# A change to a kernel

A Trainium2 kernel in Tile. Each change is traced through the code before it is run; then its result is given, and at the end why.

## The inputs

From the reference program:

~~~python
kernel_name = 'mk_seq_postln_d4_jaxref_r8_2ce64b'
~~~

The reference program's inputs, by name, type and shape:

~~~text
L0_attn_query: float32 [1, 2048, 128]
L0_attn_Wq: float32 [128, 128]
L0_attn_bq: float32 [128]
L0_attn_Wk: float32 [128, 128]
L0_attn_bk: float32 [128]
L0_attn_Wv: float32 [128, 128]
L0_attn_bv: float32 [128]
L0_attn_Wo: float32 [128, 128]
L0_attn_bo: float32 [128]
L0_ffn_router_w: float32 [8, 128]
L0_ffn_router_b: float32 [8]
L0_ffn_w1: float32 [8, 1024, 128]
L0_ffn_b1: float32 [8, 1024]
L0_ffn_w2: float32 [8, 128, 512]
L0_ffn_b2: float32 [8, 128]
L1_attn_Wq: float32 [128, 128]
L1_attn_bq: float32 [128]
L1_attn_Wk: float32 [128, 128]
L1_attn_bk: float32 [128]
L1_attn_Wv: float32 [128, 128]
L1_attn_bv: float32 [128]
L1_attn_Wo: float32 [128, 128]
L1_attn_bo: float32 [128]
L1_attn_decay_param: float32 []
L1_ffn_w1_w: float32 [512, 128]
L1_ffn_w1_s: float32 [512]
L1_ffn_w2_w: float32 [512, 128]
L1_ffn_w2_s: float32 [512]
L1_ffn_h1_w: float32 [512, 512]
L1_ffn_h1_s: float32 [512]
L1_ffn_h2_w: float32 [512, 512]
L1_ffn_h2_s: float32 [512]
L1_ffn_w3_w: float32 [128, 512]
L1_ffn_w3_s: float32 [128]
L2_attn_W_in: float32 [128, 256]
L2_attn_conv_x_w: float32 [4, 1, 128]
L2_attn_conv_x_b: float32 [128]
L2_attn_conv_z_w: float32 [4, 1, 128]
L2_attn_conv_z_b: float32 [128]
L2_attn_W_xdbl: float32 [128, 96]
L2_attn_W_dt: float32 [64, 128]
L2_attn_inv_dt: float32 [128]
L2_attn_D: float32 [128]
L2_attn_W_out: float32 [256, 128]
L2_attn_b_out: float32 [128]
L2_ffn_wqkv: float32 [2, 128, 1536]
L2_ffn_q_scale: float32 [2, 64]
L2_ffn_k_scale: float32 [2, 64]
L2_ffn_wo: float32 [2, 512, 128]
L2_ffn_ln_g: float32 [2, 128]
L2_ffn_ln_b: float32 [2, 128]
L2_ffn_w1: float32 [2, 128, 682]
L2_ffn_b1: float32 [2, 682]
L2_ffn_w2: float32 [2, 341, 128]
L2_ffn_b2: float32 [2, 128]
L3_attn_scaling: float32 [64]
L3_attn_qkv_w: float32 [1536, 128]
L3_attn_qkv_b: float32 [1536]
L3_attn_o_w: float32 [128, 1024]
L3_attn_o_b: float32 [128]
L3_ffn_w1_w: float32 [512, 128]
L3_ffn_w1_s: float32 [512]
L3_ffn_w2_w: float32 [512, 128]
L3_ffn_w2_s: float32 [512]
L3_ffn_h1_w: float32 [512, 512]
L3_ffn_h1_s: float32 [512]
L3_ffn_h2_w: float32 [512, 512]
L3_ffn_h2_s: float32 [512]
L3_ffn_w3_w: float32 [128, 512]
L3_ffn_w3_s: float32 [128]
~~~

## The kernel

This version passes the check below. Parts that the changes do not touch are left out, as marked.

~~~python
from contextlib import ExitStack
import numpy as np
import concourse.bass as bass
from concourse import mybir
from concourse._compat import with_exitstack
F32 = mybir.dt.float32
AF = mybir.ActivationFunctionType
ALU = mybir.AluOpType
AX = mybir.AxisListType
PSUM = bass.MemoryType.PSUM
MAIN = {mybir.EngineType.PE, mybir.EngineType.DVE, mybir.EngineType.Activation, mybir.EngineType.Pool}
NT = 2048
D = 128
TB = 512
NB = NT // TB
NTILE = NT // 128
HID = 341
NEG = -1e30
ALL = ("l0a", "l0f", "l1a", "l1f", "l2a", "l2f", "l3a", "l3f")
def _widths(items):
    at, n = {}, 0
    for name, w in items:
        at[name] = (n, n + w)
        n += w
    return at, n
VEC, NVEC = _widths(
    [("l0a_bo", 1), ("l1a_bq", 1), ("l1a_bk", 1), ("l1a_bo", 1)]
    + [(f"{f}_{s}", 1 if s == "w3" else 4) for f in ("l1f", "l3f") for s in ("w1", "w2", "h1", "h2", "w3")]
    + [("l2a_cxb", 1), ("l2a_czb", 1), ("l2a_inv", 1), ("l2a_D", 1), ("l2a_bo", 1)]
    + [(f"l2f{i}_{s}", w) for i in (0, 1) for s, w in (("lg", 1), ("lb", 1), ("b1a", 3), ("b1g", 3), ("b2", 1))]
    + [("l3a_sc", 1), ("l3a_bq", 8), ("l3a_bk", 4), ("l3a_bo", 1)]
)
ROW, NROW = _widths(
    [("l0a_b", 384), ("l0f_rb", 8), ("l1a_b", 256), ("l1a_p", 1), ("l2f0_qk", 256), ("l2f1_qk", 256), ("l3a_bv", 256)]
    + [("l2a_cw", 1024)]
)
CON, NCON = _widths(
    [("ident", 128), ("head", 16), ("sin", 16), ("cos", 16), ("lag", 128), ("past", 128), ("pos", 128), ("left", 1)]
    + [("band", 128), ("band0", 128), ("iota", 8)]
    + [("spread", 512), ("gather", 128), ("state", 1)]
)
FFW = 2 * 512 + 2 * 2048 + 512
# ... lines 43 to 49 stand in the diff
    def put(name, a):
        lo, hi = CON[name]
        c[: a.shape[0], lo:hi] = a.reshape(a.shape[0], -1)
    p = np.arange(128)
    put("ident", np.eye(128))
    put("head", p[:, None] // 8 == np.arange(16)[None])
    idx = np.float32(np.pi / 2) * np.arange(1, NT + 1, dtype=np.float32) / np.float32(NT)
    put("sin", np.sin(idx).reshape(NTILE, 128).T)
    put("cos", np.cos(idx).reshape(NTILE, 128).T)
    put("lag", np.maximum(p[None] - 1 - p[:, None], 0))
    put("past", p[:, None] < p[None])
    put("pos", np.broadcast_to(p[None], (128, 128)))
    put("left", 127 - p[:, None])
    j, row = np.arange(128)[None], p[:, None] % 64
    inside = (j >= row) & (j <= row + 64)
    put("band", np.where(inside, 0, NEG))
    put("band0", np.where(inside & ((j >= 64) | (p[:, None] >= 64)), 0, NEG))
    put("iota", np.broadcast_to(np.arange(8)[None], (128, 8)))
    eight = 8 * np.arange(4)[None, :, None]
    put("spread", (p % 32)[:, None, None] == eight + (p % 8)[None, None])
    put("gather", np.arange(32)[None, None] == eight + (p % 8)[:, None, None])
    put("state", -(p // 8 + 1.0))
# ... lines 72 to 74 left out
    t = np.arange(NT, dtype=f)
    freqs = t[:, None] * inv_freq[None]
    base = (half + f(0.4 * 64)) / f(1.4 * 64)
    power = (t - f(NT // 2)) / f(32)
    scale = base[None] ** power[:, None]
    cos, sin = np.cos(freqs), np.sin(freqs)
    rows = []
    for s in (scale, f(1) / scale):
        rows.append(np.concatenate([cos * s, cos * s], 1))
    for s in (scale, f(1) / scale):
        rows.append(np.concatenate([-sin * s, sin * s], 1))
    rot = np.stack(rows, 1).astype(f)
    rot = rot.reshape(NTILE, 128, 256).transpose(1, 0, 2).reshape(128, NTILE * 256)
    return c, np.ascontiguousarray(rot)
def _cols(v, n):
    v = np.asarray(v).reshape(-1)
    out = np.zeros(n * 128, v.dtype)
    out[: v.size] = v
    return out.reshape(n, 128).T
def _chunks(w):
    w = np.asarray(w)
    k = -(-w.shape[0] // 128)
    out = np.zeros((k * 128, w.shape[1]), w.dtype)
    out[: w.shape[0]] = w
    return out.reshape(k, 128, -1).transpose(1, 0, 2).reshape(128, -1)
def _lay_out(i):
    i = {k: np.asarray(v) for k, v in i.items()}
    con, rot = _tables()
    out = {"xT": i["L0_attn_query"].reshape(NT, D).T, "con": con, "rot": rot}
    cat = lambda *a: np.concatenate(a, axis=1)
    for n, a in (("l0a", "L0_attn"), ("l1a", "L1_attn")):
        out[f"w_{n}"] = cat(*(i[f"{a}_W{s}"] for s in "qkvo"))
    out["w_rt"] = i["L0_ffn_router_w"].T
    m1 = i["L0_ffn_w1"].transpose(2, 0, 1)
    m2 = i["L0_ffn_w2"].transpose(0, 2, 1).reshape(8, 4, 128, 128).transpose(2, 0, 1, 3).reshape(128, 8, 512)
    out["w_ex"] = np.concatenate([m1, m2], axis=2).reshape(128, -1)
    out["b_ex"] = np.concatenate([i["L0_ffn_b1"], i["L0_ffn_b2"]], axis=1).reshape(72, 128)
    for n, a in (("l1f", "L1_ffn"), ("l3f", "L3_ffn")):
        out[f"w_{n}"] = cat(*(_chunks(i[f"{a}_{w}_w"].T) for w in ("w1", "w2", "h1", "h2", "w3")))
    dt = np.zeros((128, 128), np.float32)
    dt[:64] = i["L2_attn_W_dt"]
    out["w_l2a"] = cat(i["L2_attn_W_in"], i["L2_attn_W_xdbl"], _chunks(i["L2_attn_W_out"]), dt)
    for n in (0, 1):
# ... lines 118 to 124 stand in the diff
        vec[:, lo:hi] = _cols(v, hi - lo)
    put("l0a_bo", i["L0_attn_bo"])
    for s in ("bq", "bk", "bo"):
        put(f"l1a_{s}", i[f"L1_attn_{s}"])
    for n, a in (("l1f", "L1_ffn"), ("l3f", "L3_ffn")):
        for s in ("w1", "w2", "h1", "h2", "w3"):
            put(f"{n}_{s}", i[f"{a}_{s}_s"])
    for s in "xz":
        put(f"l2a_c{s}b", i[f"L2_attn_conv_{s}_b"])
    put("l2a_inv", i["L2_attn_inv_dt"])
    put("l2a_D", i["L2_attn_D"])
    put("l2a_bo", i["L2_attn_b_out"])
    for n in (0, 1):
        put(f"l2f{n}_lg", i["L2_ffn_ln_g"][n])
        put(f"l2f{n}_lb", i["L2_ffn_ln_b"][n])
        put(f"l2f{n}_b1a", i["L2_ffn_b1"][n][:HID])
        put(f"l2f{n}_b1g", i["L2_ffn_b1"][n][HID:])
        put(f"l2f{n}_b2", i["L2_ffn_b2"][n])
    put("l3a_sc", np.concatenate([i["L3_attn_scaling"]] * 2))
    put("l3a_bq", i["L3_attn_qkv_b"][:1024])
    bk = i["L3_attn_qkv_b"][1024:1280].reshape(4, 64)
    put("l3a_bk", np.concatenate([bk, bk], 1))
    put("l3a_bo", i["L3_attn_o_b"])
    out["vec"] = vec
    row = np.zeros((1, NROW), np.float32)
    def put_row(name, *vs):
        lo, hi = ROW[name]
        row[0, lo:hi] = np.concatenate([np.asarray(v).reshape(-1) for v in vs])
    put_row("l0a_b", i["L0_attn_bq"], i["L0_attn_bk"], i["L0_attn_bv"])
    put_row("l0f_rb", i["L0_ffn_router_b"])
    put_row("l1a_b", i["L1_attn_bk"], i["L1_attn_bv"])
    put_row("l1a_p", i["L1_attn_decay_param"])
    for n in (0, 1):
        q, k = i["L2_ffn_q_scale"][n], i["L2_ffn_k_scale"][n]
        put_row(f"l2f{n}_qk", q, k, q[32:], q[:32], k[32:], k[:32])
    put_row("l3a_bv", i["L3_attn_qkv_b"][1280:])
    put_row("l2a_cw", np.concatenate([i[f"L2_attn_conv_{s}_w"].reshape(4, 128) for s in "xz"], 1))
# ... lines 162 to 168 stand in the diff
            self.coming += {"l0f": [], "l2f": ["w_l2f0", "w_l2f1"]}.get(s, [f"w_{s}"])
        pool = lambda n, b, **k: ctx.enter_context(tc.tile_pool(name=n, bufs=b, **k))
        self.const = pool("const", 1)
# ... lines 172 to 185 stand in the diff
    def tile(self, pool, shape, tag, bufs=None):
        return pool.tile(shape, F32, tag=tag, name=tag, bufs=bufs)
    def c(self, name):
        lo, hi = CON[name]
        return self.con[:, lo:hi]
    def v(self, name, k=0, rows=128):
        lo = VEC[name][0] + k
        return self.vec[:rows, lo : lo + 1]
    def r(self, name):
        lo, hi = ROW[name]
        return self.row[:, lo:hi]
# ... lines 197 to 203 stand in the diff
        self.load_ahead()
        return self.loaded.pop(name)
    def new_x(self):
        return self.tile(self.xs, [128, NT], "xT")
    def normed(self, r):
        return self.normed_rows(self.turned_rows(r))
    def turned_rows(self, r):
        tp = self.tile(self.ps_t, [128, 4, 128], "tp")
        for j in range(4):
            self.nc.tensor.transpose(tp[:, j, :], r[:, j * 128 : (j + 1) * 128], self.ident)
        return tp
    def normed_rows(self, tp):
        ln = self.moments(tp)
        self.root(ln)
        return self.scaled(tp, ln)
    def moments(self, tp):
        nc = self.nc
        st = self.tile(self.ln, [128, 4, 6], "ln_st")
        mv = self.tile(self.ln, [128, 4, 2], "ln_mv")
        for j in range(4):
            nc.vector.bn_stats(st[:, j, :], tp[:, j, :])
        for j in range(4):
            nc.vector.bn_aggr(mv[:, j, :], st[:, j, :])
        return mv, self.tile(self.ln, [128, 4], "ln_rs")
    def root(self, ln):
        nc = self.nc
        mv, rs = ln
        nc.gpsimd.tensor_scalar(rs, mv[:, :, 1], 1e-5, None, ALU.add)
        nc.gpsimd.tensor_tensor(rs, rs, self.mhalf, ALU.pow)
    def scaled(self, tp, ln):
        mv, rs = ln
        xn = self.tile(self.ln, [128, 4, 128], "ln_xn")
        for j in range(4):
            self.nc.vector.tensor_scalar(
                xn[:, j, :], tp[:, j, :], mv[:, j, 0:1], rs[:, j : j + 1], ALU.subtract, ALU.mult
            )
        return xn
    def flipped(self, xn):
        tp = self.tile(self.ps_t, [128, 4, 128], "tp")
        for j in range(4):
            self.nc.tensor.transpose(tp[:, j, :], xn[:, j, :], self.ident)
        return tp.rearrange("p a b -> p (a b)")
    def finish(self, r, b, x_new):
        self.put(self.normed(r), b, x_new)
    def put(self, xn, b, x_new):
        if x_new is None:
            self.nc.sync.dma_start(
                out=self.out[b * TB : (b + 1) * TB, :].rearrange("(a p) d -> p a d", p=128), in_=xn
            )
        else:
            self.nc.scalar.copy(x_new[:, b * TB : (b + 1) * TB], self.flipped(xn))
    def softplus(self, out, x, t1, t2):
        nc = self.nc
        nc.scalar.activation(t1, x, AF.Abs)
        nc.scalar.activation(t1, t1, AF.Exp, scale=-1.0)
        nc.scalar.activation(t2, t1, AF.Ln, bias=1.0)
        nc.vector.scalar_tensor_tensor(t2, x, 0.0, t2, ALU.max, ALU.add)
# ... lines 261 to 263 left out
    def l0a(self, xT, x_new):
        nc, tc = self.nc, self.tc
        w = self.weights("w_l0a")
        with (
            tc.tile_pool(name="l0a", bufs=2) as sb,
            tc.tile_pool(name="l0a1", bufs=1) as one,
            tc.tile_pool(name="l0a_p", bufs=2, space=PSUM) as ps,
            tc.tile_pool(name="l0a_p1", bufs=1, space=PSUM) as ps1,
        ):
            qT = self.tile(one, [128, 2, NT], "qT")
            kv = [self.tile(ps1, [128, 258], f"kv{i}") for i in (0, 1)]
            for b in range(NB):
# ... lines 276 to 285 left out
                wide = lambda x: x.unsqueeze(3).to_broadcast([128, 4, 32, 8])
# ... lines 287 to 305 left out
                tp = self.tile(self.ps_t, [128, 4, 128], "tp")
# ... lines 307 to 325 left out
                tp = self.tile(self.ps_t, [128, 4, 128], "tp")
# ... lines 327 to 362 left out
    def load_experts(self, pool):
        nc, g = self.nc, self.g
        BF = mybir.dt.bfloat16
# ... lines 366 to 375 left out
        self.dram = self.ctx.enter_context(self.tc.tile_pool(name="dram", bufs=1, space=bass.MemoryType.DRAM))
        rows = self.dram.tile([3, 72, 128], BF, tag="b_rows", name="b_rows")
# ... lines 378 to 388 left out
    def l0f(self, xT, x_new):
# ... lines 390 to 392 left out
        with (
            tc.tile_pool(name="l0f", bufs=2) as sb,
            tc.tile_pool(name="l0f1", bufs=1) as one,
            tc.tile_pool(name="l0f_h", bufs=2, space=PSUM) as psh,
            tc.tile_pool(name="l0f_a", bufs=2, space=PSUM) as psa,
        ):
# ... lines 399 to 403 left out
            pos = self.c("pos")
# ... lines 405 to 431 left out
                tp = self.tile(self.ps_t, [128, 4, 128], "tp")
# ... lines 433 to 440 left out
            wide = lambda x: x.unsqueeze(2).to_broadcast([128, NTILE, 8])
# ... lines 442 to 445 left out
            for i in (0, 1):
                m = small([128, NTILE], f"top{i}")
                nc.vector.tensor_reduce(m, lg, AX.X, ALU.max)
                at = small([128, NTILE, 8], "at")
# ... lines 450 to 462 left out
            both = self.tile(one, [128, NTILE, 8], "both")
# ... lines 464 to 523 left out
            slot, row = parts
# ... lines 525 to 545 left out
            xg_of, xt_of, h_of, a_of, e_of = {}, {}, {}, {}, {}
# ... lines 547 to 552 left out
            def turn(n):
                tp = self.tile(self.ps_t, [128, 4, 128], "tp")
                nc.tensor.transpose(tp[:, 0, :], xg_of.pop(n), self.ident)
                xt = self.tile(sb, [128, 128], "xt")
                nc.scalar.copy(xt, tp[:, 0, :])
                xt_of[n] = xt
# ... lines 559 to 584 left out
            def result(n):
# ... lines 586 to 589 left out
                at = self.tile(sb, [128, 4, 128], "aT")
                nc.vector.tensor_copy(at, tp)
                y = self.tile(self.ps_t, [128, 4, 128], "tp")
# ... lines 593 to 637 left out
    def l1a(self, xT, x_new):
        nc, tc = self.nc, self.tc
        w = self.weights("w_l1a")
        with (
            tc.tile_pool(name="l1a", bufs=2) as sb,
            tc.tile_pool(name="l1a1", bufs=1) as one,
            tc.tile_pool(name="l1a_p", bufs=3, space=PSUM) as ps,
            tc.tile_pool(name="l1a_p1", bufs=1, space=PSUM) as ps1,
        ):
# ... lines 647 to 666 left out
            for b in range(NB):
# ... lines 668 to 670 left out
                qT = self.tile(sb, [128, 4, 128], "qT")
# ... lines 672 to 678 left out
                kT = self.tile(sb, [128, 512], "kT")
# ... lines 680 to 698 left out
                for j in range(4):
# ... lines 700 to 710 left out
                    new = self.tile(sb, [128, 128], "mem")
# ... lines 712 to 716 left out
                oT = self.tile(sb, [128, 512], "oT")
# ... lines 718 to 723 left out
    def ternary(self, name, xT, x_new):
# ... lines 725 to 729 left out
        with (
            tc.tile_pool(name=name, bufs=2) as sb,
            tc.tile_pool(name=f"{name}_p", bufs=6, space=PSUM) as ps,
# ... lines 733 to 766 left out
    def l2a(self, xT, x_new):
# ... lines 768 to 773 left out
        with (
            tc.tile_pool(name="l2a", bufs=2) as sb,
            tc.tile_pool(name="l2a1", bufs=1) as one,
            tc.tile_pool(name="l2a_p", bufs=1, space=PSUM) as ps,
        ):
# ... lines 779 to 781 left out
            wb = self.tile(one, [128, 2, 16, 8], "wb")
# ... lines 783 to 789 left out
            def conv(b, i, got):
                p = self.tile(self.ps_t, [128, 512], "tp")
                for k in (1, 0, 2, 3):
                    lo = max(0, 1 - k) if b == 0 else 0
                    hi = min(512, 513 - k) if b == NB - 1 else 512
                    at = b * TB + k - 1
# ... lines 796 to 816 left out
                p = self.tile(self.ps_t, [128, 512], "tp")
# ... lines 818 to 822 left out
                p = self.tile(self.ps_t, [128, 512], "tp")
# ... lines 824 to 842 left out
                    p = self.tile(self.ps_t, [128, 512], "tp")
# ... lines 844 to 866 left out
                p = self.tile(self.ps_t, [128, 512], "tp")
# ... lines 868 to 893 left out
            pairs = [(a, j) for j in range(4) for a in (0, 2)]
# ... lines 895 to 966 left out
    def l2f(self, x0T, x_new):
        nc, tc = self.nc, self.tc
        BF = mybir.dt.bfloat16
        w0 = self.weights("w_l2f0")
        ws = [w0, self.loaded.pop("w_l2f1")]
        T = 2 * NTILE
        with (
            tc.tile_pool(name="l2f", bufs=2) as sb,
            tc.tile_pool(name="l2f1", bufs=1) as one,
            tc.tile_pool(name="l2f_p2", bufs=3, space=PSUM) as ps2,
        ):
# ... lines 978 to 993 left out
            h_of, qk_of, sq_of, rn_of, v_of, vo_of, q_of, k_of = {}, {}, {}, {}, {}, {}, {}, {}
            e_of, et_of, o_of, x1_of, h2_of, xn_of, hn_of, f_of, r_of = {}, {}, {}, {}, {}, {}, {}, {}, {}
            rot_of, late = {}, []
# ... lines 997 to 1012 left out
            def normed_late(n, b, r):
                tp = self.turned_rows(r)
                ln = self.moments(tp)
                self.root(ln)
                def scaled():
                    xn_of[n, b] = self.scaled(tp, ln)
                late.append(scaled)
            def project(t):
# ... lines 1021 to 1042 left out
                wide = lambda a: a.unsqueeze(2).to_broadcast([128, 2, 8, a.shape[2]])
# ... lines 1044 to 1051 left out
                p = self.tile(self.ps_t, [128, 512], "tp")
# ... lines 1053 to 1079 left out
            def turn(t):
                tp = self.tile(ps2, [128, 8, 128], "p2")
                qkf = qk_of.pop(t)
                for c in range(8):
                    nc.tensor.transpose(tp[:, c, :], qkf[:, c * 128 : (c + 1) * 128], self.ident)
                qT = self.tile(sb, [128, 4, 128], "qT")
                kT = self.tile(sb, [128, 4, 192], "kT", bufs=3)
                nc.scalar.copy(qT, tp[:, 0:4])
                nc.scalar.copy(kT[:, :, 64:192], tp[:, 4:8])
                if t % NTILE == 0:
                    nc.gpsimd.memset(kT[:, :, 0:64], 0.0)
                else:
                    nc.gpsimd.tensor_copy(kT[:, :, 0:64], k_of[t - 1][:, :, 128:192])
                q_of[t], k_of[t] = qT, kT
            def probs(t):
                s = self.tile(ps2, [128, 2, 4, 128], "p2")
                qT, kT = q_of.pop(t), k_of[t]
# ... lines 1097 to 1122 left out
            def exponentials(t):
                nc.scalar.activation(e_of[t], e_of[t], AF.Exp)
            def quotients(t):
                e = e_of[t]
                den = self.tile(sb, [128, 2, 4], "den")
# ... lines 1128 to 1130 left out
            def turn_probs(t):
# ... lines 1132 to 1136 left out
                et = self.tile(sb, [128, 2, 4, 128], "et")
                nc.scalar.copy(et, tp)
                et_of[t] = et
            def mixed(t):
                n, i = divmod(t, NTILE)
                b, j = divmod(i, 4)
                if j == 0:
                    o_of[n, b] = self.tile(sb, [128, 4, TB], "oT")
                et, vs = et_of.pop(t), (vo_of.pop(t), v_of[t])
                po = self.tile(self.ps_t, [128, 4, 128], "tp")
                for c in range(4):
                    for half in (0, 1):
                        m = slice(64 * half, 64 * half + 64)
                        for r in (0, 1):
                            h = 2 * c + r
                            nc.tensor.matmul(
                                po[64 * r : 64 * r + 64, c, m],
                                lhsT=vs[half][:, h * 64 : (h + 1) * 64],
                                rhs=et[:, r, c, m],
                                start=True,
                                stop=True,
                            )
                nc.scalar.copy(o_of[n, b][:, :, j * 128 : (j + 1) * 128], po)
            def ff1(n, b):
                w, cols = ws[n], slice(b * TB, (b + 1) * TB)
                wo = w[:, 1536:2048].rearrange("p (k m) -> p k m", k=4)
                oT = o_of.pop((n, b))
                y = self.tile(self.ps_t, [128, 512], "tp")
# ... lines 1165 to 1189 left out
            def ff4(n, b, cs):
                w1 = ws[n][:, 2048 : 2048 + 2 * HID]
                hn = hn_of[n, b]
                if 0 in cs:
                    f_of[n, b] = self.tile(sb, [128, 3, 512], "f", bufs=1)
                f = f_of[n, b]
                for c in cs:
                    m = min(128, HID - c * 128)
                    p = self.tile(ps2, [128, 1024], "p2")
                    for i in (0, 1):
                        at = i * HID + c * 128
# ... lines 1201 to 1213 left out
            def ff5(n, b):
                w2 = ws[n][:, 2048 + 2 * HID : L2FW].rearrange("p (k m) -> p k m", k=3)
                cols = slice(b * TB, (b + 1) * TB)
                f, x1 = f_of.pop((n, b)), x1_of[n, b]
                y = self.tile(self.ps_t, [128, 512], "tp")
# ... lines 1219 to 1221 left out
                if n == 0:
                    nc.vector.scalar_tensor_tensor(x2[:, cols], y, self.v("l2f0_b2"), x1, ALU.add, ALU.add)
                    if b == NB - 1:
                        self.load_ahead()
                else:
                    r = self.tile(sb, [128, TB], "r", bufs=1)
                    nc.vector.scalar_tensor_tensor(r, y, self.v("l2f1_b2"), x1, ALU.add, ALU.add)
                    nc.gpsimd.tensor_add(r, r, x0T[:, cols])
                    r_of[n, b] = r
            def ff6(n, b):
                if n == 1:
                    normed_late(n, b, r_of.pop((n, b)))
            def ff7(n, b):
                if n == 1:
                    self.put(xn_of.pop((n, b)), b, x_new)
            pieces = (ff1, ff2, ff3, ff4a, None, ff4c, ff5, ff6, ff7)
            def forward(tick):
                for k, piece in reversed(list(enumerate(pieces))):
                    vb, rest = divmod(tick - 8 - k, 4)
                    if piece and rest == 0 and 0 <= vb < T // 4:
                        piece(*divmod(vb, NB))
            rotation(0)
            shifted(0, 0)
            with self.tc.manual_schedule(engines=MAIN - {mybir.EngineType.Pool}):
                for tick in range(T + 13):
                    due = lambda lag: 0 <= tick - lag < T
# ... lines 1248 to 1251 left out
                    if due(5):
                        mixed(tick - 5)
                    forward(tick)
                    if due(4):
                        turn_probs(tick - 4)
                    if due(2):
                        turn(tick - 2)
                    if due(3):
                        exponentials(tick - 3)
                    if due(0):
                        norms(tick)
                    if due(3):
                        quotients(tick - 3)
                    while late:
                        late.pop(0)()
                    if due(0):
                        normalized(tick)
# ... lines 1269 to 1281 stand in the diff
            small = self.tile(one, [128, 2], "small")
            self.softplus(scale, self.v("l3a_sc"), small[:, 0:1], small[:, 1:2])
# ... lines 1284 to 1387 stand in the diff
                f = rec_of[k]
                nc.scalar.activation(f, f, AF.Exp)
# ... lines 1390 to 1462 stand in the diff
        nc.sync.dma_start(out=x[:, b * TB : (b + 1) * TB], in_=g["xT"][:, b * TB : (b + 1) * TB])
    net.load_ahead()
    experts = ExitStack()
    if "l0f" in stages:
        net.load_experts(experts.enter_context(tc.tile_pool(name="experts", bufs=1)))
    steps = {
        "l0a": net.l0a,
        "l0f": net.l0f,
        "l1a": net.l1a,
        "l1f": lambda a, b: net.ternary("l1f", a, b),
        "l2a": net.l2a,
        "l2f": net.l2f,
        "l3a": net.l3a,
        "l3f": lambda a, b: net.ternary("l3f", a, b),
    }
    banks = None
    for s in stages:
        x_new = None if s == stages[-1] else net.new_x()
        n = 1 if s == "l3a" else 2
        if n != banks:
            if banks:
                shared.close()
            shared = ExitStack()
            net.ps_t = shared.enter_context(tc.tile_pool(name=f"ps_t{len(net.coming)}", bufs=n, space=PSUM))
            banks = n
# ... lines 1488 to 1493 stand in the diff
    import concourse.bacc as bacc
    import concourse.tile as tile
    nc = bacc.Bacc("TRN2", target_bir_lowering=False, num_devices=1)
    g = {
        k: nc.dram_tensor(f"in_{k}_dram", a.shape, mybir.dt.from_np(a.dtype), kind="ExternalInput").ap()
        for k, a in arrays.items()
    }
    out = nc.dram_tensor("out_0_dram", (NT, D), F32, kind="ExternalOutput").ap()
    with tile.TileContext(nc) as tc:
        _program(tc, g, out, stages)
    return nc
def kernel(**inputs):
    from concourse.bass_utils import run_bass_kernel_spmd as run
    arrays = _lay_out(inputs)
    nc = _build(arrays)
    r = run(nc, [{f"in_{k}_dram": a for k, a in arrays.items()}], core_ids=[0])
    return r.results[0]["out_0_dram"].reshape(1, NT, D)
~~~

## The check

Each version is built for the chip and then run in the instruction-level simulator with its race detector on. The run must end, and the outputs must be finite and agree with the reference within bounds. A version can fail by a data race, a semaphore race, a deadlock, NaN or inf, wrong values, a read of memory that it has not written, or a refusal by the build. The simulator fills memory that was never written with NaN and refuses most reads of bytes that still belong to an earlier tile. Tile gives a tile its slot at its first write; tiles of one tag take their slots in the order in which the code first writes them, while other ready work may be reordered; a deadlock over slots is found when the kernel is built. The race detector takes semaphore waits and drains, with what follows from them, as order. Queue order serves between TensorE's matmuls and transposes, except in the row-tile case below; on another engine it does not order a compute instruction's write after an earlier compute instruction's read, whatever the distance. It also counts as data races, when nothing orders them, two engines on one PSUM bank and 32-partition quadrant, reads included; two matmuls from different row tiles of one tiling mode into one bank and quadrant; and two Pool instructions in which different Q7 cores both read or both write the same 16 partitions, the cores being counted from each operand's start partition. A wait on an engine's compute instruction covers its earlier compute instructions. Most reads of SBUF or PSUM bytes last written under another tensor's name are refused, padding included.

## Change 1, to the kernel above

~~~diff
--- before.py
+++ after.py
@@ -43,7 +43,11 @@
 L2FW = 1536 + 512 + 2 * HID + 384
 WIDTHS = {
     "w_l0a": 512, "w_l1a": 512, "w_l1f": FFW, "w_l2a": 736,
-    "w_l2f0": L2FW, "w_l2f1": L2FW, "w_l3a": 2560, "w_l3f": FFW,
+    "w_l2f0": L2FW, "w_l2f1": L2FW, "w_l3a": 3072, "w_l3f": FFW,
+}
+SLOTS = {
+    "w_l0a": "wb", "w_l1a": "ws", "w_l1f": "wb", "w_l2a": "ws", "w_l2f0": "wb", "w_l2f1": "ws", "w_l3a": "ws",
+    "w_l3f": "wb",
 }
 def _tables():
     c = np.zeros((128, NCON), np.float32)
@@ -118,7 +122,9 @@
         out[f"w_l2f{n}"] = cat(
             i["L2_ffn_wqkv"][n], _chunks(i["L2_ffn_wo"][n]), i["L2_ffn_w1"][n], _chunks(i["L2_ffn_w2"][n])
         )
-    out["w_l3a"] = cat(i["L3_attn_qkv_w"].T, _chunks(i["L3_attn_o_w"].T))
+    wo = np.asarray(i["L3_attn_o_w"]).T.reshape(16, 64, 128)
+    heads = [4 * g + h for g in range(4) for h in (0, 2)] + [4 * g + h for g in range(4) for h in (1, 1, 3, 3)]
+    out["w_l3a"] = cat(i["L3_attn_qkv_w"].T, _chunks(wo[heads].reshape(-1, 128)))
     vec = np.zeros((128, NVEC), np.float32)
     def put(name, v):
         lo, hi = VEC[name]
@@ -162,7 +168,7 @@
     out["row"] = row
     return {k: np.ascontiguousarray(v) for k, v in out.items()}
 class _Net:
-    def __init__(self, ctx, tc, g, out, stages):
+    def __init__(self, ctx, tc, g, out, stages, rows_ctx):
         self.ctx, self.tc, self.nc, self.g, self.out = ctx, tc, tc.nc, g, out
         self.loaded, self.coming = {}, []
         for s in stages:
@@ -172,14 +178,17 @@
         self.wts = pool("wts", 1)
         self.xs = pool("xs", 2)
         self.ln = pool("ln", 2)
+        rows = rows_ctx.enter_context(tc.tile_pool(name="rows", bufs=1))
         self.ps_t = None
         nc = self.nc
         self.con = self.tile(self.const, [128, NCON], "con")
         nc.scalar.dma_start(out=self.con, in_=g["con"])
         self.vec = self.tile(self.const, [128, NVEC], "vec")
         nc.scalar.dma_start(out=self.vec, in_=g["vec"])
-        self.row = self.tile(self.const, [128, NROW], "row")
+        self.row = self.tile(rows, [128, NROW], "row")
         nc.scalar.dma_start(out=self.row, in_=g["row"].to_broadcast([128, NROW]))
+        self.bv = self.tile(self.const, [128, 256], "bv")
+        nc.gpsimd.tensor_copy(self.bv, self.r("l3a_bv"))
         self.mhalf = self.tile(self.const, [128, 4], "mhalf")
         nc.vector.memset(self.mhalf, -0.5)
         self.ident = self.c("ident")
@@ -197,7 +206,7 @@
     def load_ahead(self):
         if self.coming:
             name = self.coming.pop(0)
-            w = self.tile(self.wts, [128, WIDTHS[name]], f"w{len(self.coming) % 2}")
+            w = self.tile(self.wts, [128, WIDTHS[name]], SLOTS[name])
             self.nc.sync.dma_start(out=w, in_=self.g[name])
             self.loaded[name] = w
     def weights(self, name):
@@ -1269,13 +1278,13 @@
     def l3a(self, xT, x_new):
         nc, tc = self.nc, self.tc
         w = self.weights("w_l3a")
-        wo = w[:, 1536:2560].rearrange("p (k m) -> p k m", k=8)
+        wo = w[:, 1536:3072].rearrange("p (k m) -> p k m", k=12)
         rows = (slice(0, 64), slice(64, 128))
         with (
             tc.tile_pool(name="l3a", bufs=2) as sb,
             tc.tile_pool(name="l3a1", bufs=1) as one,
-            tc.tile_pool(name="l3a_s", bufs=2, space=PSUM) as ps,
-            tc.tile_pool(name="l3a_t", bufs=1, space=PSUM) as pst,
+            tc.tile_pool(name="l3a_d", bufs=2, space=bass.MemoryType.DRAM) as dram,
+            tc.tile_pool(name="l3a_s", bufs=3, space=PSUM) as ps,
             tc.tile_pool(name="l3a_o", bufs=1, space=PSUM) as pso,
         ):
             scale = self.tile(one, [128, 1], "scale")
@@ -1284,104 +1293,112 @@
             nc.vector.tensor_scalar(scale, scale, float(np.float32(1.442695041) / np.float32(8.0)), None, ALU.mult)
             bqs = self.tile(one, [128, 8], "bqs")
             nc.vector.tensor_scalar(bqs, self.vec[:, VEC["l3a_bq"][0] : VEC["l3a_bq"][1]], scale, None, ALU.mult)
-            kT = self.tile(one, [128, 4, NT // 2], "kT")
+            kT = self.tile(one, [128, 4, NT], "kT")
             v = self.tile(one, [128, NTILE, 256], "v")
-            for b in (0, 1):
+            chunks = kT.rearrange("p g (j m k) -> p g j m k", m=NB, k=32)
+            for b in range(NB):
                 for g in range(4):
                     p = self.tile(ps, [128, 2, 512], "s")[:, 0, :]
-                    for h, r in enumerate(rows):
-                        at = (b + 2 * h) * TB
+                    for r in rows:
                         nc.tensor.matmul(
                             p[r, :],
                             lhsT=w[:, 1024 + g * 64 : 1088 + g * 64],
-                            rhs=xT[:, at : at + TB],
+                            rhs=xT[:, b * TB : (b + 1) * TB],
                             start=True,
                             stop=True,
                         )
-                    nc.scalar.activation(
-                        kT[:, g, b * TB : (b + 1) * TB], p, AF.Identity, bias=self.v("l3a_bk", g)
-                    )
-            for t in range(NTILE):
+                    to = chunks[:, g, :, b, :]
+                    at = p.rearrange("p (j k) -> p j k", k=32)
+                    if g % 2:
+                        nc.vector.tensor_scalar(to, at, self.v("l3a_bk", g), None, ALU.add)
+                    else:
+                        nc.scalar.activation(to, at, AF.Identity, bias=self.v("l3a_bk", g))
+            oA = self.tile(one, [128, 4, 512], "oA")
+            oB = self.tile(one, [128, 8, 512], "oB")
+            xp = oA.rearrange("p c t -> p (c t)")
+            for b in range(NB):
+                nc.gpsimd.tensor_copy(
+                    xp.rearrange("p (j m k) -> p j m k", m=NB, k=32)[:, :, b, :],
+                    xT[:, b * TB : (b + 1) * TB].rearrange("p (j k) -> p j k", k=32),
+                )
+            for j in range(NTILE):
                 p = self.tile(ps, [128, 2, 512], "s")[:, 0, :]
                 nc.tensor.matmul(
-                    p[:, 0:256], lhsT=xT[:, t * 128 : (t + 1) * 128], rhs=w[:, 1280:1536], start=True, stop=True
+                    p[:, 0:256], lhsT=xp[:, 128 * j : 128 * j + 128], rhs=w[:, 1280:1536], start=True, stop=True
                 )
-                nc.vector.tensor_add(v[:, t, :], p[:, 0:256], self.r("l3a_bv"))
-            groups = [(b, g, t) for b in range(NB) for g in range(4) for t in range(4)]
-            n = 4 * len(groups)
-            q_of, nm_of, den_of, e_of, et_of, po_of, pos_of, rec_of, on_of, oT_of = ({} for _ in range(10))
-            def queries(b, c):
-                p = self.tile(self.ps_t, [128, 512], "tp")
+                nc.vector.tensor_add(v[:, j, :], p[:, 0:256], self.bv)
+            groups = [(b, t, g) for b in range(NB) for t in range(4) for g in range(4)]
+            n = 2 * len(groups)
+            q_of, nm_of, den_of, e_of, et_of, po_of, pos_of, rec_of, ot_of, oT_of = ({} for _ in range(10))
+            st_of, f_of, eb_of, etb_of, pob_of, r_of = ({} for _ in range(6))
+            def queries(s):
+                b, t, g = groups[s // 2]
+                c = 2 * g + s % 2
+                at = b * TB + t * 128
+                p = self.tile(self.ps_t, [128, 512], "tp")[:, 0:128]
                 nc.tensor.matmul(
-                    p, lhsT=w[:, c * 128 : (c + 1) * 128], rhs=xT[:, b * TB : (b + 1) * TB], start=True, stop=True
+                    p, lhsT=w[:, c * 128 : (c + 1) * 128], rhs=xT[:, at : at + 128], start=True, stop=True
                 )
-                q = self.tile(sb, [128, 512], "qT", bufs=4)
-                nc.scalar.activation(q, p, AF.Identity, bias=bqs[:, c : c + 1], scale=scale)
-                qx = self.tile(sb, [128, 512], "qx", bufs=4)
+                q = self.tile(sb, [128, 128], "qT", bufs=5)
+                nc.gpsimd.tensor_scalar(q, p, scale, bqs[:, c : c + 1], ALU.mult, ALU.add)
+                qx = self.tile(sb, [128, 128], "qx", bufs=5)
                 nc.sync.dma_start(out=qx[64:128, :], in_=q[0:64, :])
                 nc.sync.dma_start(out=qx[0:64, :], in_=q[64:128, :])
-                q_of[b, 2 * c] = (q, qx)
-                q_of[b, 2 * c + 1] = (qx, q)
-            def scores(u, c):
-                k, h = divmod(u, 4)
-                b, g, t = groups[k]
+                q_of[s] = (q, qx)
+            def scores_a(s, c):
+                k, h = divmod(s, 2)
+                g = groups[k][2]
                 if h == 0 and c == 0:
-                    nm_of[k] = self.tile(sb, [128, 4, 2], "nm", bufs=3)
-                    den_of[k] = self.tile(sb, [128, 4, 2], "den", bufs=3)
+                    nm_of[k] = self.tile(sb, [128, 2, 2], "nm", bufs=3)
+                    den_of[k] = self.tile(sb, [128, 2, 2], "den", bufs=3)
                 p = self.tile(ps, [128, 2, 512], "s")
                 for i, r in enumerate(rows):
+                    at = (2 * c + i) * 512
                     nc.tensor.matmul(
-                        p[:, i, :],
-                        lhsT=q_of[b, 4 * g + h][i][r, t * 128 : (t + 1) * 128],
-                        rhs=kT[r, g, c * 512 : (c + 1) * 512],
-                        start=True,
-                        stop=True,
+                        p[:, i, :], lhsT=q_of[s][i][r, :], rhs=kT[r, g, at : at + 512], start=True, stop=True
                     )
                 p = p.rearrange("p h k -> p (h k)")
                 nc.vector.tensor_reduce(nm_of[k][:, h, c : c + 1], p, AX.X, ALU.max, negate=True)
-                return p
-            def exponentials(u, c, p):
-                k, h = divmod(u, 4)
-                e = self.tile(sb, [128, 1024], f"e{c}")
+                e_of[s, c] = p
+            def exponentials_a(s, c):
+                k, h = divmod(s, 2)
+                e = self.tile(sb, [128, 1024], "e", bufs=3)
                 nc.scalar.activation(
-                    e, p, AF.Exp, bias=nm_of[k][:, h, c : c + 1], accum_out=den_of[k][:, h, c : c + 1]
+                    e, e_of[s, c], AF.Exp, bias=nm_of[k][:, h, c : c + 1], accum_out=den_of[k][:, h, c : c + 1]
                 )
-                e_of[u, c] = e
-            def turn(u, c):
-                e = e_of.pop((u, c))
-                tp = [self.tile(pst, [128, 8, 64], f"t{i}") for i in (0, 1)]
+                e_of[s, c] = e
+            def turn_a(s, c):
+                e = e_of.pop((s, c))
+                tp = self.tile(ps, [128, 2, 512], "s").rearrange("p i (j q) -> p i j q", j=8)
                 for j in range(8):
                     for i, r in enumerate(rows):
-                        nc.tensor.transpose(tp[i][:, j, :], e[r, j * 128 : (j + 1) * 128], self.ident[r, r])
-                et = self.tile(sb, [128, 2, 8, 64], f"et{c}")
-                nc.vector.tensor_copy(et[:, 0], tp[0])
-                nc.scalar.copy(et[:, 1], tp[1])
-                et_of[u, c] = et
-            def mixed(u):
-                k, h = divmod(u, 4)
-                g = groups[k][1]
-                if h == 0:
-                    po_of[k] = self.tile(pso, [128, 4, 128], "po")
-                ets = [et_of.pop((u, c)) for c in (0, 1)]
+                        nc.tensor.transpose(tp[:, i, j, :], e[r, j * 128 : (j + 1) * 128], self.ident[r, r])
+                et = self.tile(sb, [128, 2, 8, 64], f"et{c}", bufs=2 - c)
+                nc.scalar.copy(et, tp)
+                et_of[s, c] = et
+            def mixed_a(s):
+                k, h = divmod(s, 2)
+                g = groups[k][2]
+                po = self.tile(pso, [128, 128], "poa")
+                ets = [et_of.pop((s, c)) for c in (0, 1)]
                 for j in range(8):
                     for c, r in enumerate(rows):
-                        t = j // 4 * 8 + c * 4 + j % 4
                         nc.tensor.matmul(
-                            po_of[k][r, h, :].rearrange("p (i q) -> p i q", i=2),
-                            lhsT=v[:, t, g * 64 : (g + 1) * 64],
+                            po[r, :].rearrange("p (i q) -> p i q", i=2),
+                            lhsT=v[:, 8 * c + j, g * 64 : (g + 1) * 64],
                             rhs=ets[c][:, :, j, :],
                             start=j == 0,
                             stop=j == 7,
                         )
-                if h == 3:
-                    pos_of[k] = self.tile(sb, [128, 4, 128], "pos")
-                    nc.scalar.copy(pos_of[k], po_of.pop(k))
-            wide = lambda x: x.unsqueeze(2).to_broadcast([128, 4, 2])
+                if h == 0:
+                    pos_of[k] = self.tile(sb, [128, 2, 128], "pos")
+                nc.gpsimd.tensor_copy(pos_of[k][:, h, :], po)
+            wide = lambda x: x.unsqueeze(2).to_broadcast([128, 2, 2])
             def factors1(k):
                 nm = nm_of.pop(k)
-                m = self.tile(sb, [128, 4], "m4")
+                m = self.tile(sb, [128, 2], "m2")
                 nc.vector.tensor_reduce(m, nm, AX.X, ALU.min)
-                f = self.tile(sb, [128, 4, 2], "f8")
+                f = self.tile(sb, [128, 2, 2], "f4")
                 nc.gpsimd.tensor_sub(f, wide(m), nm)
                 rec_of[k] = f
             def factors2(k):
@@ -1390,73 +1407,199 @@
                 nc.gpsimd.tensor_mul(den_of[k], den_of[k], f)
             def factors3(k):
                 f = rec_of[k]
-                m = self.tile(sb, [128, 4], "s4")
+                m = self.tile(sb, [128, 2], "s2")
                 nc.vector.tensor_reduce(m, den_of.pop(k), AX.X, ALU.add)
                 nc.vector.reciprocal(m, m)
                 nc.gpsimd.tensor_mul(f, f, wide(m))
             def divided(k):
-                tp = self.tile(self.ps_t, [128, 4, 128], "tp")
+                tp = self.tile(self.ps_t, [128, 4, 128], "tp")[:, 0:2]
                 pos = pos_of.pop(k)
-                for h in range(4):
+                for h in range(2):
                     nc.tensor.transpose(tp[:, h, :], pos[:, h, :], self.ident)
-                ot = self.tile(sb, [128, 4, 2, 64], "ot")
+                ot_of[k] = tp
+            def divided2(k):
+                ot = self.tile(sb, [128, 2, 2, 64], "ot")
                 nc.vector.tensor_mul(
                     ot.rearrange("p h c d -> p (h c) d"),
-                    tp.rearrange("p h (c d) -> p (h c) d", c=2),
-                    rec_of.pop(k).rearrange("p h c -> p (h c)").unsqueeze(2).to_broadcast([128, 8, 64]),
+                    ot_of[k].rearrange("p h (c d) -> p (h c) d", c=2),
+                    rec_of.pop(k).rearrange("p h c -> p (h c)").unsqueeze(2).to_broadcast([128, 4, 64]),
                 )
-                on = self.tile(sb, [128, 4, 64], "on")
+                on = self.tile(sb, [128, 2, 64], "on")
                 nc.gpsimd.tensor_add(on, ot[:, :, 0, :], ot[:, :, 1, :])
-                on_of[k] = on
+                ot_of[k] = on
             def turned(k):
-                b, g, t = groups[k]
-                if g == 0 and t == 0:
-                    oT_of[b] = self.tile(one, [128, 8, 512], "oT", bufs=2)
-                tp = self.tile(self.ps_t, [128, 4, 128], "tp")
-                on = on_of.pop(k).rearrange("p h d -> p (h d)")
+                b, t, g = groups[k]
+                tp = self.tile(self.ps_t, [128, 4, 128], "tp")[:, 0]
+                nc.tensor.transpose(tp, ot_of.pop(k).rearrange("p h d -> p (h d)"), self.ident)
+                nc.gpsimd.tensor_copy(oA[:, g, t * 128 : (t + 1) * 128], tp)
+            def scores_b(s, x):
+                g = groups[s // 2][2]
+                if x == 0:
+                    st_of[s] = self.tile(sb, [128, 5, 8], "st", bufs=3)
+                p = self.tile(ps, [128, 2, 512], "s")
+                for m in range(NB):
+                    for i, r in enumerate(rows):
+                        at = (2 * x + i) * 32
+                        nc.tensor.matmul(
+                            p[32 * m : 32 * m + 32, i, :],
+                            lhsT=q_of[s][1 - i][r, at : at + 32],
+                            rhs=chunks[r, g, :, m, :],
+                            start=True,
+                            stop=True,
+                        )
+                nc.vector.tensor_reduce(st_of[s][:, 4, 2 * x : 2 * x + 2], p, AX.X, ALU.max, negate=True)
+                eb_of[s, x] = p
+            def exponentials_b(s, x):
+                e = self.tile(sb, [128, 2, 512], f"eb{x}", bufs=3)
+                st = st_of[s]
                 for i in (0, 1):
-                    nc.tensor.transpose(tp[:, i, :], on[:, i * 128 : (i + 1) * 128], self.ident)
-                nc.scalar.copy(oT_of[b][:, 2 * g : 2 * g + 2, t * 128 : (t + 1) * 128], tp[:, 0:2])
-            def out(b):
+                    at = 2 * x + i
+                    nc.scalar.activation(
+                        e[:, i, :],
+                        eb_of[s, x][:, i, :],
+                        AF.Exp,
+                        bias=st[:, 4, at : at + 1],
+                        accum_out=st[:, 4, 4 + at : 5 + at],
+                    )
+                eb_of[s, x] = e
+                if x:
+                    q_of.pop(s)
+                    d = dram.tile([NB, 32, 8], F32, tag="std", name="std")
+                    nc.sync.dma_start(out=d.rearrange("m q f -> (m q) f"), in_=st[:, 4, :])
+                    for a in range(4):
+                        nc.sync.dma_start(out=st[32 * a : 32 * a + 32, 0:4, :], in_=d.rearrange("m q f -> q m f"))
+            def joined1(s):
+                st = st_of[s]
+                mn = self.tile(sb, [128, 4], "mn")
+                nc.vector.tensor_reduce(mn, st[:, 0:4, 0:4].rearrange("p m f -> p f m"), AX.X, ALU.min)
+                d = self.tile(sb, [128, 5, 4], "dm")
+                nc.gpsimd.tensor_sub(d, st[:, :, 0:4], mn.unsqueeze(1).to_broadcast([128, 5, 4]))
+                f_of[s] = d
+            def joined2(s):
+                d = f_of[s]
+                nc.scalar.activation(d, d, AF.Exp, scale=-1.0)
+                dn = self.tile(sb, [128, 4, 4], "dn")
+                nc.gpsimd.tensor_mul(dn, d[:, 0:4, :], st_of.pop(s)[:, 0:4, 4:8])
+                st_of[s] = dn
+            def joined3(s):
+                d = f_of.pop(s)
+                den = self.tile(sb, [128, 4], "db")
+                nc.vector.tensor_reduce(den, st_of.pop(s).rearrange("p m f -> p f m"), AX.X, ALU.add)
+                nc.vector.reciprocal(den, den)
+                f = self.tile(sb, [128, 4], "fb")
+                nc.gpsimd.tensor_mul(f, d[:, 4, :], den)
+                for x in (0, 1):
+                    e = eb_of[s, x]
+                    nc.gpsimd.tensor_mul(
+                        e, e, f[:, 2 * x : 2 * x + 2].unsqueeze(2).to_broadcast([128, 2, 512])
+                    )
+            def turn_b(s, x):
+                if x == 0:
+                    etb_of[s] = self.tile(sb, [128, 4, 512], "etb")
+                nc.vector.transpose(
+                    etb_of[s][:, 2 * x : 2 * x + 2, :].rearrange("p i k -> p (i k)"),
+                    eb_of.pop((s, x)).rearrange("p i k -> p (i k)"),
+                )
+            def mixed_b(s):
+                b, t, g = groups[s // 2]
+                po = self.tile(pso, [128, 128], "pob")
+                et = etb_of.pop(s)
+                for j in range(NTILE):
+                    r = rows[j % 2]
+                    nc.tensor.matmul(
+                        po[r, :].rearrange("p (i q) -> p i q", i=4),
+                        lhsT=v[:, j, g * 64 : (g + 1) * 64],
+                        rhs=et[:, :, 32 * j : 32 * j + 32],
+                        start=j < 2,
+                        stop=j >= NTILE - 2,
+                    )
+                nc.gpsimd.tensor_copy(oB[:, 2 * g + s % 2, t * 128 : (t + 1) * 128], po)
+            def out1(b):
                 y = self.tile(self.ps_t, [128, 512], "tp")
-                oT = oT_of.pop(b)
-                for c in range(8):
-                    nc.tensor.matmul(y, lhsT=wo[:, c, :], rhs=oT[:, c, :], start=c == 0, stop=c == 7)
+                for c in range(12):
+                    nc.tensor.matmul(
+                        y, lhsT=wo[:, c, :], rhs=oA[:, c, :] if c < 4 else oB[:, c - 4, :], start=c == 0, stop=c == 11
+                    )
                 r = self.tile(sb, [128, TB], "r", bufs=1)
                 nc.vector.scalar_tensor_tensor(
                     r, y, self.v("l3a_bo"), xT[:, b * TB : (b + 1) * TB], ALU.add, ALU.add
                 )
-                self.finish(r, b, x_new)
-            pairs = [(b, c) for b in range(NB) for c in range(8)]
-            for c in (0, 1):
-                queries(*pairs[c])
-            for c in (0, 1):
-                exponentials(0, c, scores(0, c))
-            steps = ((factors1, 3), (factors2, 4), (factors3, 5), (divided, 6), (turned, 7))
-            for u in range(n + 6):
-                if u < n:
-                    turn(u, 0)
-                if u + 1 < n:
-                    both = [scores(u + 1, c) for c in (0, 1)]
-                    exponentials(u + 1, 0, both[0])
-                if u < n:
-                    turn(u, 1)
-                if u + 1 < n:
-                    exponentials(u + 1, 1, both[1])
-                if 0 < u <= n:
-                    mixed(u - 1)
-                for step, late in steps:
-                    k, h = divmod(u - late, 4)
-                    if h == 0 and 0 <= k < len(groups):
-                        step(k)
-                k, h = divmod(u - 9, 16)
-                if h == 12 and k % 4 == 3 and k > 0:
-                    out(groups[k * 4 + 3][0])
-                if u % 8 == 4 and u // 8 + 2 < len(pairs):
-                    queries(*pairs[u // 8 + 2])
+                r_of[b] = r
+            def out2(b):
+                r_of[b] = self.turned_rows(r_of[b])
+            def out3(b):
+                tp = r_of[b]
+                ln = self.moments(tp)
+                self.root(ln)
+                r_of[b] = tp, ln
+            def out4(b):
+                r_of[b] = self.scaled(*r_of[b])
+            def out5(b):
+                self.put(r_of.pop(b), b, x_new)
+            have = lambda s: 0 <= s < n
+            def late(f, s, by, odd):
+                k, h = divmod(s - by, 2)
+                if h == odd and 0 <= k < len(groups):
+                    f(k)
+            def ends(f, s, by):
+                if (s - by) % 32 == 31 and have(s - by):
+                    f((s - by) // 32)
+            def step(s):
+                new = have(s + 1)
+                if new:
+                    scores_a(s + 1, 0)
+                if have(s):
+                    turn_a(s, 0)
+                if have(s - 1):
+                    joined3(s - 1)
+                late(factors1, s, 0, 1)
+                if new:
+                    exponentials_a(s + 1, 0)
+                    scores_b(s + 1, 0)
+                ends(out1, s, 3)
+                ends(out2, s, 4)
+                if new:
+                    exponentials_b(s + 1, 0)
+                if have(s - 2):
+                    turn_b(s - 2, 1)
+                ends(out3, s, 4)
+                late(divided2, s, 3, 0)
+                if have(s - 1):
+                    mixed_a(s - 1)
+                if new:
+                    scores_a(s + 1, 1)
+                if have(s):
+                    turn_a(s, 1)
+                late(factors2, s, 0, 1)
+                if new:
+                    exponentials_a(s + 1, 1)
+                    scores_b(s + 1, 1)
+                late(factors3, s, 1, 1)
+                if have(s):
+                    joined1(s)
+                if have(s - 1):
+                    turn_b(s - 1, 0)
+                ends(out4, s, 4)
+                if new:
+                    exponentials_b(s + 1, 1)
+                if have(s):
+                    joined2(s)
+                if have(s - 2):
+                    mixed_b(s - 2)
+                late(divided, s, 2, 0)
+                late(turned, s, 3, 0)
+                ends(out5, s, 4)
+                if have(s + 3):
+                    queries(s + 3)
+            with tc.manual_schedule(engines=MAIN - {mybir.EngineType.Pool}):
+                for s in (0, 1):
+                    queries(s)
+                for s in range(-1, n + 5):
+                    step(s)
 @with_exitstack
 def _program(ctx: ExitStack, tc, g, out, stages=ALL):
-    net = _Net(ctx, tc, g, out, stages)
+    rows_ctx = ExitStack()
+    net = _Net(ctx, tc, g, out, stages, rows_ctx)
     nc = net.nc
     x = net.new_x()
     for b in range(NB):
@@ -1488,6 +1631,8 @@
         steps[s](x, x_new)
         if s == "l0f":
             experts.close()
+        if s == "l2f" or s == stages[-1]:
+            rows_ctx.close()
         x = x_new
     shared.close()
 def _build(arrays, stages=ALL):
~~~

### Trace

1. The diff, hunk by hunk.
 - `WIDTHS`/`SLOTS`: `w_l3a` grows from 2560 to 3072 columns, and weight tags become the fixed names `wb` and `ws`.
 - `_lay_out`: the output weights are regrouped into 12 chunks of 128 rows, some heads twice.
 - `_Net.__init__`: `row` moves to a `rows` pool that can be closed, and `bv` is copied out of it.
 - `load_ahead`: the tag comes from `SLOTS`.
 - `l3a` pools: `l3a_s` goes from 2 to 3 buffers, `l3a_t` is removed, a DRAM pool `l3a_d` is added, `l3a_o` stays.
 - `l3a` keys and values: `kT` holds all 2048 keys in permuted order, and `xp` (over `oA`) feeds `v`.
 - `l3a` body: an `a` path for heads 0 and 2, a `b` path for heads 1 and 3, Pool evacuations, and a manual schedule.
 - `_program`: `rows_ctx` is created, passed on and closed after `l2f` or the last stage.

2. Layout of `wo`. `reshape(16, 64, 128)` gives 16 heads. The first list takes 8 entries (heads 0, 2 of each g), the second 16 (1, 1, 3, 3). That is 24 × 64 = 1536 rows, so `_chunks` makes 12 × 128 = 1536 columns. 1536 + 1536 = 3072, which agrees with `WIDTHS` and with `w[:, 1536:3072]`, `k=12`. Chunk g < 4 pairs with `oA[:, g]`, and chunk 4 + 2g + (s % 2) pairs with `oB[:, 2 * g + s % 2]`. The doubled head sums the two partition halves that `mixed_b` accumulates separately. Closed by `oA[:, c, :] if c < 4 else oB[:, c - 4, :]`.

3. Weight slots. Under the old rule `len(self.coming) % 2`, `w_l3a` shared a slot with `w_l2f0`. Now it shares `ws` with `w_l2f1`. In `ff5` the call `self.load_ahead()` comes at n = 0, b = 3, while `w_l2f1` is still read by the n = 1 pieces. Is that a cycle? The write must wait until `w_l2f1` is released, after its later readers. The only instruction held is a sync-queue DMA. The manual schedule covers `MAIN` without Pool, and SP is not in `MAIN`. The printed part of `l2f` has no later sync DMA that its readers need, as `put` uses sync only when `x_new is None`. The load is late, but no cycle appears in the printed lines.

4. `bv`. `nc.gpsimd.tensor_copy(self.bv, self.r("l3a_bv"))` follows the DMA that fills `row` on all 128 partitions, and a tracked dependency orders it. `VEC` constants are in `const`, so closing `rows` does not touch them. In the printed `l3a`, the only use of `r("l3a_bv")` became `self.bv`. Whether hidden lines of `ternary` use `row` is not printed, but `ROW` has no `l3f` entry. Closed by `+ nc.vector.tensor_add(v[:, j, :], p[:, 0:256], self.bv)`.

5. PSUM space in `l3a`, added per partition. Is there room for the third `s` buffer?
 - `l3a_s`: `[128, 2, 512]` fp32 is 4096 bytes, two banks; three buffers take 6 banks.
 - `l3a_o`: `bufs=1`, but it now has two tags, `poa` and `pob`. Each is `[128, 128]` fp32, 512 bytes, padded to a whole bank; 2 banks.
 - `ps_t`: `n = 1 if s == "l3a" else 2`, tag `tp`, at most 2048 bytes; 1 bank.
 The sum is 6 + 2 + 1 = 9 banks, 18 KiB. The Trainium skill's PSUM page gives 8 banks of 2 KiB, 16 KiB per partition.

6. Check of that count on the code before. `l3a_s` 2 × 2 = 4, `l3a_t` tags `t0` and `t1` (`[128, 8, 64]`, 2048 bytes) 2, `po` 1, `ps_t` 1: 8 banks exactly. The change removes 2 banks (`t0`, `t1`), adds 2 (third `s`) and adds one more (`pob` besides `poa`). The method reproduces a full but legal memory before and an overflow after. No pool is freed earlier: `shared` holds `ps_t` through the stage, `ps` and `pso` are in the same `with`, and all tags are used in the loop. The overflow stands.

7. Pool operands. `queries` makes `p = self.tile(self.ps_t, [128, 512], "tp")[:, 0:128]`, and `ps_t` is opened with `space=PSUM`. Then `nc.gpsimd.tensor_scalar(q, p, scale, bqs[:, c : c + 1], ALU.mult, ALU.add)` reads it on GpSimd. The first trip, `queries(0)`, already does so: b = t = g = 0, c = 0, p holds 128 fp32 columns. The PSUM page of the Trainium skill says that GpSimd has no port to PSUM and that such an operand fails verification. Is any of the other Pool work the same? `mixed_a` copies `po` from `pso`, `turned` copies `tp` from `ps_t`, `mixed_b` copies `po` from `pso`: four sites, every trip. These are explicit `nc.gpsimd` calls, not engine-agnostic ones, so no line lets another engine be picked. The removed lines used `nc.scalar` for these evacuations. This is a second independent refusal.

8. Row tiles in `scores_b`. For i = 0 the operands are on partitions 0–63 and write bank 0 of `p`; for i = 1 partitions 64–127 write bank 1. Outputs at `32 * m` are four column tiles. Each bank gets one row tile only. `turn_a` likewise keeps i per bank: `tp[:, i, j, :]`. No conflict there, closed by the bank index `i`.

9. Query slots. `queries(s + 3)` runs at the end of step s. At first `queries(0)`, `queries(1)`, then step −1 makes q for 2. `q_of.pop(s)` happens in `exponentials_b(s, 1)` in step s − 1. Before `queries(s + 3)` the unused ones are s + 2 only, so five buffers suffice. `q_of[s][1 - i][r]` selects qx for i = 0: `qx[0:64]` is `q[64:128]`, the second head, as intended.

10. DRAM round trip. `std` is written from `st[:, 4, :]` and read by four DMAs under the same tile name; the write precedes the reads in code. `st[:, 0:4]` is filled on all four 32-partition groups before `joined1` reads it. Each group's four m blocks are filled by `d.rearrange("m q f -> q m f")`. Closed by the loop `for a in range(4)`.

11. Weighing. The numeric parts checked hold. Two faults meet the build before any simulation: nine PSUM banks asked of eight, and GpSimd operands in PSUM. Both are certain on every schedule and of the same kind. Whichever is reported first, the forecast is that the build refuses the kernel, most likely for lack of PSUM space in `l3a` or for the Pool operand in `queries`.

Verdict before the run: the build refuses it (chance of passing: 3 in 100).

### Result

The version was refused by the build.

~~~text
ValueError: I-8654 (InstTensorScalarPtr): ins[0], tensor 'tp_8651', is in PSUM, which the Pool engine (nc.gpsimd) cannot read or write, and the compiler refuses it. Issue this instruction on nc.vector or nc.scalar, or give it a tensor in SBUF
  line 1648, in _build: _program(tc, g, out, stages)
  line 1631, in _program: steps[s](x, x_new)
  line 1596, in l3a: queries(s)
  line 1343, in queries: nc.gpsimd.tensor_scalar(q, p, scale, bqs[:, c : c + 1], ALU.mult, ALU.add)
~~~

## Trying a fix

Step 7 found it: the message names `tp_8651`, read by the Pool `tensor_scalar` in `queries`. Copies in `mixed_a`, `turned` and `mixed_b` repeat the slip, so all four go to `nc.vector`. Step 5's nine banks go too, by one `po` tag; the forecast covers other slot repairs.

~~~diff
--- before.py
+++ after.py
@@ -1341,5 +1341,5 @@
                 )
                 q = self.tile(sb, [128, 128], "qT", bufs=5)
-                nc.gpsimd.tensor_scalar(q, p, scale, bqs[:, c : c + 1], ALU.mult, ALU.add)
+                nc.vector.tensor_scalar(q, p, scale, bqs[:, c : c + 1], ALU.mult, ALU.add)
                 qx = self.tile(sb, [128, 128], "qx", bufs=5)
                 nc.sync.dma_start(out=qx[64:128, :], in_=q[0:64, :])
@@ -1363,5 +1363,5 @@
             def exponentials_a(s, c):
                 k, h = divmod(s, 2)
-                e = self.tile(sb, [128, 1024], "e", bufs=3)
+                e = self.tile(sb, [128, 1024], "e", bufs=2)
                 nc.scalar.activation(
                     e, e_of[s, c], AF.Exp, bias=nm_of[k][:, h, c : c + 1], accum_out=den_of[k][:, h, c : c + 1]
@@ -1380,5 +1380,5 @@
                 k, h = divmod(s, 2)
                 g = groups[k][2]
-                po = self.tile(pso, [128, 128], "poa")
+                po = self.tile(pso, [128, 128], "po")
                 ets = [et_of.pop((s, c)) for c in (0, 1)]
                 for j in range(8):
@@ -1393,5 +1393,5 @@
                 if h == 0:
                     pos_of[k] = self.tile(sb, [128, 2, 128], "pos")
-                nc.gpsimd.tensor_copy(pos_of[k][:, h, :], po)
+                nc.vector.tensor_copy(pos_of[k][:, h, :], po)
             wide = lambda x: x.unsqueeze(2).to_broadcast([128, 2, 2])
             def factors1(k):
@@ -1432,5 +1432,5 @@
                 tp = self.tile(self.ps_t, [128, 4, 128], "tp")[:, 0]
                 nc.tensor.transpose(tp, ot_of.pop(k).rearrange("p h d -> p (h d)"), self.ident)
-                nc.gpsimd.tensor_copy(oA[:, g, t * 128 : (t + 1) * 128], tp)
+                nc.vector.tensor_copy(oA[:, g, t * 128 : (t + 1) * 128], tp)
             def scores_b(s, x):
                 g = groups[s // 2][2]
@@ -1442,5 +1442,5 @@
                         at = (2 * x + i) * 32
                         nc.tensor.matmul(
-                            p[32 * m : 32 * m + 32, i, :],
+                            p[32 * m : 32 * m + 32, i, :].rearrange("p (j k) -> p j k", k=32),
                             lhsT=q_of[s][1 - i][r, at : at + 32],
                             rhs=chunks[r, g, :, m, :],
@@ -1503,5 +1503,5 @@
             def mixed_b(s):
                 b, t, g = groups[s // 2]
-                po = self.tile(pso, [128, 128], "pob")
+                po = self.tile(pso, [128, 128], "po")
                 et = etb_of.pop(s)
                 for j in range(NTILE):
@@ -1514,5 +1514,5 @@
                         stop=j >= NTILE - 2,
                     )
-                nc.gpsimd.tensor_copy(oB[:, 2 * g + s % 2, t * 128 : (t + 1) * 128], po)
+                nc.vector.tensor_copy(oB[:, 2 * g + s % 2, t * 128 : (t + 1) * 128], po)
             def out1(b):
                 y = self.tile(self.ps_t, [128, 512], "tp")
@@ -1557,4 +1557,6 @@
                     exponentials_a(s + 1, 0)
                     scores_b(s + 1, 0)
+                late(divided, s, 3, 0)
+                late(divided2, s, 3, 0)
                 ends(out1, s, 3)
                 ends(out2, s, 4)
@@ -1564,5 +1566,4 @@
                     turn_b(s - 2, 1)
                 ends(out3, s, 4)
-                late(divided2, s, 3, 0)
                 if have(s - 1):
                     mixed_a(s - 1)
@@ -1587,5 +1588,4 @@
                 if have(s - 2):
                     mixed_b(s - 2)
-                late(divided, s, 2, 0)
                 late(turned, s, 3, 0)
                 ends(out5, s, 4)
~~~

No Pool operand stays in PSUM, and 6 + 1 + 1 banks fit. The single `tp` slot would have deadlocked: `queries` and `out2` ran between `divided` and `divided2`, which now sit together before `out1`. SBUF, about 216 KB by count against about 212,800 bytes, drops 4096 with two `e` buffers, of which two are live at most. The `scores_b` output only takes its operand's shape. Left-out lines and the narrow SBUF margin remain the risk; passing is slightly likelier. Chance of passing: 58 in 100.

The patched version passed the check.

The run confirms the patch as a whole; the patched version was not run on a chip. It cures the fault: all four reads leave Pool. It gives up the separate `poa` and `pob` banks, the third `e` buffer and the lead of `divided` over `divided2`. No run tested alone the deadlock, the SBUF excess or the `scores_b` reshape. The copy in `mixed_a` could instead go to `nc.scalar`.

## Why change 1 failed

The Trainium skill's PSUM page gives the rule: GpSimd can neither read nor write PSUM. An explicit `nc.gpsimd` call leaves no other engine to choose. Before the change the query evacuation was `nc.scalar.activation(q, p, AF.Identity, ...)`, on an engine that may read PSUM. The bank excess was never reported: the refusal came first, and the patched version lacks it.

On a chip. The build refuses this version, so no program exists and nothing reaches a chip.

The trace in hindsight. The forecast was right, and step 7 decided it. Two of its phrases are false. "four sites, every trip": `late(turned, s, 3, 0)` passes only one parity of `s`, so `turned` runs on every second step; the other three run for each `s`. "The removed lines used `nc.scalar` for these evacuations": this holds for three; the `mixed_b` copy into `oB` is new and had no predecessor. The nine banks of steps 5 and 6 recount correctly, but that excess was not run alone. The trace counted the one `tp` bank without following its slot: `divided` held it into the next step, past the `tp` tile of `queries`. The patched version runs `divided` and `divided2` together; no run shows the old order being refused. No step of the trace counted SBUF, which by the count in the fix was also over its limit.

To carry over. When a change moves PSUM evacuations to `nc.gpsimd`, check the pool behind every operand of each moved instruction: a tile from a PSUM pool can be neither read nor written there. When a change adds a tag or a buffer to a PSUM pool, recount the banks. Where a tag has one slot, also check that the last read of the tile held does not itself have to wait behind the write of another tile of the tag.
